# A change to a kernel

A Trainium2 kernel in Tile. Each change is traced through the code before it is run; then its result is given, and at the end why.

## The inputs

The reference program's inputs, by name, type and shape:

~~~text
x: float32 [16, 1024, 128]
adj: int32 [1024, 1024]
L0_gnn_Wq: float32 [128, 128]
L0_gnn_Wk: float32 [128, 128]
L0_gnn_Wv: float32 [128, 128]
L0_gnn_Wo: float32 [128, 128]
L0_gnn_bo: float32 [128]
L0_gnn_ln1_g: float32 [128]
L0_gnn_ln1_b: float32 [128]
L0_gnn_W1: float32 [128, 256]
L0_gnn_b1: float32 [256]
L0_gnn_W2: float32 [256, 128]
L0_gnn_b2: float32 [128]
L0_gnn_ln2_g: float32 [128]
L0_gnn_ln2_b: float32 [128]
L1_gnn_Wq: float32 [128, 128]
L1_gnn_Wk: float32 [128, 128]
L1_gnn_Wv: float32 [128, 128]
L1_gnn_Wo: float32 [128, 128]
L1_gnn_bo: float32 [128]
L1_gnn_ln1_g: float32 [128]
L1_gnn_ln1_b: float32 [128]
L1_gnn_W1: float32 [128, 256]
L1_gnn_b1: float32 [256]
L1_gnn_W2: float32 [256, 128]
L1_gnn_b2: float32 [128]
L1_gnn_ln2_g: float32 [128]
L1_gnn_ln2_b: float32 [128]
L2_gnn_Wq: float32 [128, 128]
L2_gnn_Wk: float32 [128, 128]
L2_gnn_Wv: float32 [128, 128]
L2_gnn_Wo: float32 [128, 128]
L2_gnn_bo: float32 [128]
L2_gnn_ln1_g: float32 [128]
L2_gnn_ln1_b: float32 [128]
L2_gnn_W1: float32 [128, 256]
L2_gnn_b1: float32 [256]
L2_gnn_W2: float32 [256, 128]
L2_gnn_b2: float32 [128]
L2_gnn_ln2_g: float32 [128]
L2_gnn_ln2_b: float32 [128]
L3_gnn_W: float32 [128, 128]
L3_gnn_a_src: float32 [128]
L3_gnn_a_dst: float32 [128]
L3_gnn_ln_gamma: float32 [128]
L3_gnn_ln_beta: float32 [128]
~~~

## The kernel

This version passes the check below. Parts that the changes do not touch are left out, as marked.

~~~python
from collections import deque
from contextlib import ExitStack, nullcontext
import concourse.bass as bass
import concourse.tile as tile
from concourse import mybir
from concourse.masks import make_identity
from concourse._compat import with_exitstack
F32 = mybir.dt.float32
F32R = mybir.dt.float32r
BF16 = mybir.dt.bfloat16
I32 = mybir.dt.int32
F8W = mybir.dt.float8e5
AF = mybir.ActivationFunctionType
OP = mybir.AluOpType
AX = mybir.AxisListType
P = 128
H = 8
HD = 16
G = 2
J = 4
SLOT = 32
EPS = 1e-5
MASKED = -1e30
FLOOR = -1e29
NEG_SLOPE = 0.2
SOON = 120
LANES = 4
FIRST = 1
AT = {"proj": (5, 7, 9, 11, 17, 19), "post": (13, 15, 17, 18, 19, 20, 21, 23, 23, 25, 27, 29, 31, 33, 37, 39)}
AT_FIRST = (12, 14, 16, 18, 20, 22)
T_AT = 25
STACK_AT = 24
AT_END = {3: (12, 21, 22, 24, 25, 26, 27, 28, 30, 31), 2: (8, 9, 13, 14, 15, 16, 17, 18, 20, 21)}
AHEAD = 4
BOTH_ON_DVE = (5, 6, 7, 13, 17, 22, 23, 24, 29, 30, 31)
TILES = {"w": 8, "x": LANES + 1, "last": 2}
BLOCKED = -57344.0
LOW_BITS = 507307272.0
HIGH_BITS = 1621981420.0
LAYER = ["Wq", "Wk", "Wv", "Wo", "bo", "ln1_g", "ln1_b", "W1", "b1", "W2", "b2", "ln2_g", "ln2_b"]
LAST = ["W", "a_src", "a_dst", "ln_gamma", "ln_beta"]
def rows_of(v, n=P):
    return bass.AP(tensor=v.tensor, offset=v.offset, ap=[[0, n], [1, v.shape[0]]])
def gnn_stack(tc: tile.TileContext, a: dict, out: bass.AP):
    nc = tc.nc
    with tc.tile_pool(name="flag", bufs=1) as fp:
        flag = fp.tile([1, 1], I32, name="flag")
        fast_path(tc, a, out, flag)
        bad = nc.values_load(flag[0:1, 0:1], min_val=0, max_val=1024)
        with tc.If(bad > 0):
            general_path(tc, a, out)
def load_layer(nc, queue, pool, a, l, names, raw=None):
    w = {}
    for n in names:
        src = a[f"L{l}_gnn_{n}"]
        if n in ("Wq", "Wk"):
            t = pool.tile([P, src.shape[1]], F32, name=f"{n}{l}")
            if raw is not None:
                queue.dma_start(raw[n], src)
                nc.vector.tensor_copy(t.rearrange("p (g j d) -> p j g d", g=G, j=J),
                                      raw[n].rearrange("p (j g d) -> p j g d", g=G, j=J))
            for g in range(G if raw is None else 0):
                queue.dma_start(t.rearrange("p (g j d) -> p g j d", g=G, j=J)[:, g],
                                src.rearrange("i (j g d) -> i g j d", g=G, j=J)[:, g])
        elif n == "b1":
            t = pool.tile([P, src.shape[0] // P], F32, name=f"{n}{l}")
            queue.dma_start(t, src.rearrange("(f p) -> p f", p=P))
        elif n == "W2":
            t = pool.tile([P, src.shape[0] // P, src.shape[1]], F32, name=f"{n}{l}")
            queue.dma_start(t, src.rearrange("(f p) d -> p f d", p=P))
        elif len(src.shape) == 2:
            t = pool.tile([P, src.shape[1]], F32, name=f"{n}{l}")
            queue.dma_start(t, src)
        else:
            t = pool.tile([P, src.shape[0]], F32, name=f"{n}{l}")
            queue.dma_start(t, rows_of(src))
        w[n] = t
    return w
def layer_norm(nc, work, half_neg, r, gain, bias):
    _, NT, D = r.shape
    st = work.tile([P, NT, 6], F32, tag="st", name="st", bufs=2)
    mv = work.tile([P, NT, 2], F32, tag="mv", name="mv", bufs=2)
    rs = work.tile([P, NT], F32, tag="rs", name="rs", bufs=2)
# ... lines 84 to 95 left out
def fast_path(ctx: ExitStack, tc: tile.TileContext, a: dict, out: bass.AP, flag):
    nc = tc.nc
    x_dram, adj = a["x"], a["adj"]
    B, N, D = x_dram.shape
    NT = N // P
    NH = N // 512
    L = 3
    FF = a["L0_gnn_W1"].shape[1]
    NF = FF // P
    const = ctx.enter_context(tc.tile_pool(name="const", bufs=1))
    work = ctx.enter_context(tc.tile_pool(name="work", bufs=1))
    psum = ctx.enter_context(tc.tile_pool(name="psum", bufs=1, space=bass.MemoryType.PSUM))
    dram = ctx.enter_context(tc.tile_pool(name="dram", bufs=1, space=bass.MemoryType.DRAM))
    def slot(dtype=F32):
        return psum.tile([P, N], dtype, tag="s", name="s", bufs=3)
    def bank():
        if head[0] or tail[0]:
            return slot()[:, :512]
        return psum.tile([P, 512], F32, tag="t", name="t", bufs=1)
    head, tail = [True], [False]
    def half_tile(name):
        return work.tile([P, 512], F32, tag="w", name=name, bufs=TILES["w"])
    def e_tile():
        return work.tile([P, J, 512], F32, tag="e", name="e", bufs=6)
    def tokens(v):
        return v.rearrange("(h j t e) d -> j e h t d", h=2, j=4, t=4)
    def load_x(b):
        t = work.tile([P, NT, D], F32, tag="x", name="x", bufs=TILES["x"])
        for j in range(4):
            queue = nc.scalar if b == 0 and j % 2 else nc.sync
            for h in range(2):
                queue.dma_start(t[j * SLOT:(j + 1) * SLOT, 4 * h:4 * h + 4], tokens(x_dram[b])[j][:, h])
        return t
    assert B % LANES == 0 and NT == 8 and D == H * HD == P and N == 2 * 512
    state = {("x", 0): load_x(0)}
    raw = {n: work.tile([P, D], F32, tag="row", name=n, bufs=2) for n in ("Wk", "Wq")}
    W = [load_layer(nc, nc.sync, const, a, 0, ("Wk", "Wq"), raw)]
    W[0].update(load_layer(nc, nc.scalar, const, a, 0, ("Wv", "bo")))
    def fetch(b):
        def run():
            state["x", b] = load_x(b)
        return run
    identf = const.tile([P, P], F32)
    make_identity(nc, identf)
    identb = const.tile([P, P], BF16)
    nc.vector.tensor_copy(identb, identf)
    half_neg = const.tile([P, NT], F32)
    nc.gpsimd.memset(half_neg, -0.5)
    ones = const.tile([P, 1], F32)
    nc.gpsimd.memset(ones, 1.0)
    blocked = const.tile([P, 1], F32)
    nc.gpsimd.memset(blocked, BLOCKED)
    chk = const.tile([P, 2, B * (L + 1)], F32)
    mask01 = const.tile([P, NT, N], F8W)
    mask_add = const.tile([P, NT, N], F8W)
    rows_in = []
    for t in range(NT):
        if t < 6:
            ai = work.tile([P, 2, N], I32, tag="e", name="ai", bufs=6)
            ai, ab = ai[:, 0], ai.bitcast(BF16)[:, 1, :N]
        else:
            ai = work.tile([P, N], I32, tag="Wk", name="ai", bufs=4)
            ab = work.tile([P, N], BF16, tag="Wq", name="ab", bufs=4)
        rows_in.append((ai, ab))
    def load_rows(ts):
        for t in ts:
            nc.sync.dma_start(rows_in[t][0], adj[t * P:(t + 1) * P, :])
    def neighbours(t):
        ai, ab = rows_in[t]
        nc.vector.tensor_scalar(ab, ai, 0.0, None, op0=OP.not_equal)
    def mask_rows(t):
        ab = rows_in[t][1]
        ps = slot(BF16)
        for k in range(NT):
            nc.tensor.transpose(ps[:, k * P:(k + 1) * P], ab[:, k * P:(k + 1) * P], identb)
        return ps
    def masks(t, ps):
        psv = ps.rearrange("p (k q) -> p k q", q=P)
        nc.vector.tensor_copy(mask01[:, :, t * P:(t + 1) * P], psv, saturate=False)
        nc.scalar.activation(mask_add[:, :, t * P:(t + 1) * P], psv, AF.Identity, scale=-BLOCKED, bias=blocked,
                             saturate=False)
    def norm_weights(queue, l):
        for n in ("ln1_g", "ln1_b", "ln2_g", "ln2_b"):
            t = const.tile([P, 1], F32, name=f"{n}c{l}")
            queue.dma_start(t, a[f"L{l}_gnn_{n}"].rearrange("(p o) -> p o", o=1))
            W[l][n + "c"] = t
    def add_bias(queue, n, l, m, k):
        t = work.tile([P, D], F32, tag="row", name="row", bufs=2)
        queue.dma_start(t, rows_of(a[f"L{l}_gnn_{n}"]))
        nc.gpsimd.tensor_add(W[k][m], W[k][m], t)
    def first_weights():
        W[0].update(load_layer(nc, nc.sync, const, a, 0, ("Wo", "b2", "W1", "b1", "W2", "ln1_g", "ln2_g")))
        norm_weights(nc.sync, 0)
    wl = {}
    w_nodes = const.tile([P, D + 2], F32)
    ln2_b_last = const.tile([P, D], F32)
    def other_weights():
        for l in range(1, L):
            W.append(load_layer(nc, nc.sync, const, a, l, [n for n in LAYER if n not in ("ln1_b", "ln2_b")]))
            norm_weights(nc.sync, l)
        nc.sync.dma_start(ln2_b_last, rows_of(a[f"L{L - 1}_gnn_ln2_b"]))
        for n in LAST:
            src = a[f"L3_gnn_{n}"]
            if n == "W":
                t = w_nodes[:, :D]
                nc.sync.dma_start(t, src)
            elif n in ("a_src", "a_dst"):
                t = const.tile([P, 1], F32, name=n)
                nc.sync.dma_start(t, src.rearrange("(p o) -> p o", o=1))
            else:
                t = const.tile([P, D], F32, name=n)
                nc.sync.dma_start(t, rows_of(src))
            wl[n] = t
    def biases():
        for l in range(L):
            if l:
                add_bias(nc.sync, "ln2_b", l - 1, "bo", l)
            add_bias(nc.sync, "ln1_b", l, "b2", l)
    def last_weights():
        a2 = const.tile([P, 2], F32)
        nc.vector.tensor_copy(a2[:, 0:1], wl["a_src"])
        nc.vector.tensor_copy(a2[:, 1:2], wl["a_dst"])
        ps = bank()
        nc.tensor.transpose(ps[:, :P], w_nodes[:, :D], identf)
        w3t = work.tile([P, P], F32, tag="row", name="w3t", bufs=2)
        nc.vector.tensor_copy(w3t, ps[:, :P])
        ps = bank()
        nc.tensor.matmul(ps[:, :2], w3t, a2, start=True, stop=True)
        nc.vector.tensor_copy(w_nodes[:, D:], ps[:, :2])
    def fold_norms():
        cols = bank()
        for l in range(L):
            b1, b2 = W[l]["ln1_bc"], W[l - 1]["ln2_bc"] if l else None
            parts = [(W[l]["W1"][:, f * P:(f + 1) * P], b1) for f in range(NF)]
            parts += [(W[l][n], b2) for n in ("Wq", "Wk", "Wv")] if l else []
            for i, (lhsT, rhs) in enumerate(parts):
                nc.tensor.matmul(cols[:, 8 * l + i:8 * l + i + 1], lhsT, rhs, start=True, stop=True)
            nc.vector.tensor_add(W[l]["b1"], W[l]["b1"], cols[:, 8 * l:8 * l + NF])
            nc.vector.tensor_scalar(W[l]["W1"], W[l]["W1"], W[l]["ln1_gc"], None, op0=OP.mult)
        full = []
        for l in range(1, L):
            for i, n in enumerate(("Wq", "Wk", "Wv")):
                t = const.tile([P, 1], F32, name=f"b{n}{l}")
                nc.vector.tensor_copy(t, cols[:, 8 * l + NF + i:8 * l + NF + i + 1])
                W[l]["b" + n] = t
                nc.vector.tensor_scalar(W[l][n], W[l][n], W[l - 1]["ln2_gc"], None, op0=OP.mult)
            t = work.tile([P, P], F32, tag="row", name="bvs", bufs=2)
            nc.vector.tensor_copy(t, W[l]["bWv"].to_broadcast([P, P]))
            full.append(t)
        ps = bank()
        for l in range(1, L):
            nc.tensor.matmul(ps[:, l * P:(l + 1) * P], full[l - 1], W[l]["Wo"], start=True, stop=True)
            nc.vector.tensor_add(W[l]["bo"], W[l]["bo"], ps[:, l * P:(l + 1) * P])
    v_bufs = []
    for i in range(2):
        t = const.tile([P, NT, H, HD + 1], F32, name=f"v{i}")
        nc.gpsimd.memset(t, 1.0)
        v_bufs.append(t)
    def soon():
        return nullcontext() if head[0] else tc.high_priority(offset=SOON)
    def xt_tile(name):
        return work.tile([P, 2, 512], F32, tag="xt", name=name, bufs=2)
    def transpose_half(dst, src, h, gain=None, bias=None):
        ps = bank()
        for t in range(4):
            nc.tensor.transpose(ps[:, t * P:(t + 1) * P], src[:, 4 * h + t, :], identf)
        dv, pv = dst.rearrange("p (j t e) -> p t j e", j=4, t=4), ps.rearrange("p (t j e) -> p t j e", j=4, t=4)
        with soon():
            if gain is None:
                nc.scalar.copy(dv, pv)
            else:
                nc.scalar.activation(dv, pv, AF.Identity, scale=gain, bias=bias)
    def send_half(src, h):
        xb = work.tile([P, 4, P], F32, tag="xb", name="xb", bufs=2)
        with tc.issue_after(behind["dve"]):
            nc.vector.transpose(xb.rearrange("p k (t e) -> p t k e", e=SLOT),
                                src[:, 4 * h:4 * h + 4, :].rearrange("p t (k e) -> p t k e", e=SLOT))
        d = dram.tile([P, 4, P], F32, tag="tr", name="tr", bufs=4)
        for j in range(4):
            nc.sync.dma_start(d.rearrange("(k e) j c -> e k j c", k=4)[:, :, j], xb[j * SLOT:(j + 1) * SLOT])
        return d
    def moved(dst, src):
        s = {}
        def send(h):
            def run():
                s[h] = send_half(src(), h)
            return run
        def get(h):
            def run():
                nc.sync.dma_start(dst()[:, h], s[h].rearrange("p j c -> p (j c)"))
            return run
        return [(1, f(h), "*") for h in range(2) for f in (send, get)]
    def by_columns(dst, lhsT, rhs, start=True, stop=True):
        for j in range(0, P, SLOT):
            cols = lhsT[:, j // SLOT, :] if len(lhsT.shape) == 3 else lhsT[:, j:j + SLOT]
            nc.tensor.matmul(dst[j:j + SLOT, :], cols, rhs, start=start, stop=stop)
    def by_slots(v):
        return v.rearrange("p (j t e) -> p t j e", j=4, t=4)
    def v3(ps):
        return ps.rearrange("p (t d) -> p t d", d=D)
    def rows(v, n=NT):
        return v[:, None, :].to_broadcast([P, n, D])
    def project(lhs, rhs, h, out, slots=True):
        ps = bank()
        for t in range(4):
            for f in range(len(lhs)):
                by_columns(ps[:, t * P:(t + 1) * P],
                           by_slots(lhs[f])[:, t] if slots else lhs[f][:, t * P:(t + 1) * P], rhs[f],
                           start=(f == 0), stop=(f == len(lhs) - 1))
        out(slice(4 * h, 4 * h + 4), ps)
    def with_stats(x):
        return (x, work.tile([P, NT, 6], F32, tag="st", name="st", bufs=4),
                work.tile([P, NT, 2], F32, tag="mv", name="mv", bufs=4))
    def stats(n, ts):
        z, st, mv = n
        for t in range(ts.start, ts.stop):
            nc.vector.bn_stats(st[:, t, :], z[:, t, :])
        for t in range(ts.start, ts.stop):
            nc.vector.bn_aggr(mv[:, t, :], st[:, t, :])
    def add_and_stats(n):
        def out(ts, ps):
            with soon():
                nc.vector.tensor_add(n[0][:, ts, :], v3(ps), n[0][:, ts, :])
            stats(n, ts)
        return out
    def normalise(n, ts):
        scalars(n, ts)
        subtract_scale(n, ts)
    def scalars(n, ts):
        mv = n[2]
        m, v = mv[:, ts, 0], mv[:, ts, 1]
        nc.gpsimd.tensor_scalar(m, m, -1.0, None, op0=OP.mult)
        nc.gpsimd.tensor_scalar(v, v, EPS, None, op0=OP.add)
        nc.gpsimd.tensor_tensor(v, v, half_neg[:, ts], OP.pow)
    def subtract_scale(n, ts):
        z, _, mv = n
        for t in range(ts.start, ts.stop):
            nc.gpsimd.tensor_scalar(z[:, t, :], z[:, t, :], mv[:, t, 0:1], mv[:, t, 1:2], op0=OP.add, op1=OP.mult)
    def scale_shift(z, gain, bias):
        n = z.shape[1]
        nc.gpsimd.tensor_mul(z, z, rows(gain, n))
        nc.gpsimd.tensor_add(z, z, rows(bias, n))
    checks = [0]
    def check_range(r):
        for k, op in enumerate((OP.min, OP.max)):
            nc.vector.tensor_reduce(chk[:, k, checks[0]:checks[0] + 1].bitcast(I32), r.bitcast(I32), AX.X, op)
        checks[0] += 1
    def proj_tasks(m):
        b, l = blocks[m]
        w = W[l]
        def split(n, h):
            def run():
                if h == 0:
                    state[n, m] = [work.tile([P, N], F32R, tag="hl", name=i, bufs=4) for i in ("hi", "lo")]
                hi, lo = state[n, m]
                c = slice(h * 512, (h + 1) * 512)
                ps = bank()
                by_columns(ps, w[n], state["xT", m][:, h])
                with soon():
                    if l == 0:
                        nc.scalar.copy(hi[:, c], ps)
                        low[now[0]] = nc.vector.tensor_sub(lo[:, c], ps, hi[:, c].bitcast(F32)).ins
                    else:
                        b = w["b" + n]
                        nc.scalar.activation(hi[:, c], ps, AF.Identity, scale=1.0, bias=b)
                        low[now[0]] = nc.vector.scalar_tensor_tensor(lo[:, c], ps, b, hi[:, c].bitcast(F32), op0=OP.add,
                                                                     op1=OP.subtract).ins
            return run
        def v(h):
            def out(ts, ps):
                with soon():
                    nc.scalar.copy(v_bufs[m % 2][:, ts].rearrange("p t h s -> p (t h) s")[:, :, :HD],
                                   ps.rearrange("p (m d) -> p m d", d=HD))
            def run():
                need_if(("xT", m))
                project([state["xT", m][:, h]], [w["Wv"]], h, out, slots=False)
            return run
        pieces = [v(0), v(1), split("Wk", 0), split("Wk", 1), split("Wq", 0), split("Wq", 1)]
        return [(2, f, "") for f in pieces]
    def transpose_x(m, by_dma=True):
        b, l = blocks[m]
        x, xT = state["x", b], xt_tile("xT")
        state["xT", m] = xT
        if by_dma:
            put(moved(lambda: xT, lambda: x), ("xT", m))
        else:
            for h in range(2):
                transpose_half(xT[:, h], x, h)
        def scale():
            with tc.issue_after(behind["pool"]) if by_dma else nullcontext():
                nc.gpsimd.tensor_mul(x, x, rows(W[l - 1]["ln2_g"]))
        def shift():
            with tc.issue_after(behind["pool"]) if by_dma else nullcontext():
                nc.gpsimd.tensor_add(x, x, rows(W[l]["bo"]))
        if by_dma:
            put(([(4, scale, "*")] if l else []) + [(4, shift, "*")], ("shifted", m))
        else:
            shift()
    behind, low = {}, {}
    def stack(m, g):
        for pp in range(2):
            for n, order in (("Wk", (0, 1, 0, 1)), ("Wq", (0, 0, 1, 1))):
                t = work.tile([P, N], F32R, tag=n, name=n, bufs=4)
                r0 = (g * J + 2 * pp) * HD
                for i, part in enumerate(order):
                    behind["stack"] = nc.sync.dma_start(t[i:P:4, :].bitcast(F32), state[n, m][part][r0:r0 + 2 * HD, :].bitcast(F32)).ins
                state[n, g, pp] = t
    def score_step(step):
        m, g, qh, kt = step
        e = e_tile()
        q0 = qh * 512
        for pp in range(2):
            q, k = state["Wq", g, pp], state["Wk", g, pp]
            ps = slot()
            for r in range(2):
# ... lines 411 to 428 left out
    def exponentials(n=None):
        while masked and (n is not None or masked[0][0] < 2 * step_no[0] - 1):
            _, ev = masked.pop(0)
            nc.scalar.activation(ev, ev, AF.Exp, scale=HD ** -0.5)
    def av_step(step, e, acc, first, last):
        m, g, qh, kt = step
        for j in range(J):
            nc.tensor.matmul(acc[j * SLOT:j * SLOT + HD + 1, :], v_bufs[m % 2][:, kt, 2 * j + g, :], e[:, j, :],
                             start=first, stop=last)
    def finish(g, qh, acc):
        def run():
            if g == 0 and qh == 0:
                state["A"] = work.tile([P, 2, 16, G, HD], F32, tag="A", name="A", bufs=1)
                state["recs"] = work.tile([P, G, 2, 16], F32, tag="recs", name="recs", bufs=2)
            tt = work.tile([P, 16, SLOT], F32, tag="tt", name="tt", bufs=1)
            with soon(), tc.issue_after(low[now[0] - 2]) if now[0] - 2 in low else nullcontext():
                nc.vector.transpose(tt.rearrange("p a b -> p (a b)"), acc)
            rec = state["recs"][:, g, qh, :]
            with soon():
                nc.vector.reciprocal(rec, tt[:, :, HD])
                nc.gpsimd.tensor_mul(state["A"][:, qh, :, g, :], tt[:, :, :HD],
                                     rec[:, :, None].to_broadcast([P, 16, HD]))
        return run
    def post_tasks(m, quick=False):
# ... lines 453 to 456 left out
        def gather(h):
            def run():
                s["aT", h] = half_tile("aT")
                nc.vector.transpose(s["aT", h], att[:, h].rearrange("p k g d -> p (k g d)"))
                if h == 1:
                    check_range(recs.rearrange("p g h k -> p (g h k)"))
            return run
        def out_proj(h):
            def run():
                if h == 0:
                    need_if(("shifted", m))
                    s["n1"] = with_stats(state["x", b])
                project([s["aT", h]], [w["Wo"]], h, add_and_stats(s["n1"]))
                normalise(s["n1"], slice(4 * h, 4 * h + 4))
            return run
        def x1t(h, alone=False):
            def run():
                x1 = s["n1"][0]
                if h == 0:
                    s["x1T"] = xt_tile("x1T")
                transpose_half(s["x1T"][:, h], x1, h)
                if alone:
                    scale_shift(x1[:, 4 * h:4 * h + 4, :], w["ln1_g"], w["b2"])
                elif h == 1:
                    scale_shift(x1, w["ln1_g"], w["b2"])
            return run
        def x1_by(op, v):
            def run():
                with tc.issue_after(behind["pool"]):
                    op(s["n1"][0], s["n1"][0], rows(w[v]))
            return run
        def normed(ts):
            def run():
                with tc.issue_after(behind["pool"]):
                    if ts.start == 0:
                        scalars(s["n2"], slice(0, NT))
                    subtract_scale(s["n2"], ts)
            return run
        def ffn1(f, h):
            def run():
                s["h", f, h] = half_tile("hT")
                ps = bank()
                by_columns(ps, w["W1"][:, f * P:(f + 1) * P], s["x1T"][:, h])
                with soon():
                    nc.scalar.activation(s["h", f, h], ps, AF.Relu, bias=w["b1"][:, f:f + 1], scale=1.0)
            return run
        def ffn2(h, alone=False):
            def run():
                if h == 0:
                    s["n2"] = with_stats(state["x", b])
                project([s["h", f, h] for f in range(NF)], [w["W2"][:, f, :] for f in range(NF)], h,
                        add_and_stats(s["n2"]))
                if alone:
                    normalise(s["n2"], slice(4 * h, 4 * h + 4))
            return run
        def both():
            with tc.issue_after(behind["dve"]):
                gather(0)()
                gather(1)()
        def x1():
            return s["n1"][0]
        def x1T():
            if "x1T" not in s:
                s["x1T"] = xt_tile("x1T")
            return s["x1T"]
        together = [(6, both, "+w +w *"), (1, out_proj(0), "-w"), (1, out_proj(1), "-w")]
        if quick:
            together += [(5, x1t(0), ""), (1, x1t(1), "")]
        else:
            together += moved(x1T, x1)
            scaled = [(2, x1_by(nc.gpsimd.tensor_mul, "ln1_g"), "*"), (2, x1_by(nc.gpsimd.tensor_add, "b2"), "*")]
        products = [(1, ffn1(f, h), "+w") for h in range(2) for f in range(2)]
        together += products if quick else scaled[:1] + products[:1] + scaled[1:] + products[1:]
        together += [(1, ffn2(0, quick), "-w -w"), (1, ffn2(1, quick), "-w -w")]
        if not quick:
            together += [(2, normed(slice(0, 4)), "*"), (2, normed(slice(4, NT)), "*")]
        alone = [[(1, gather(h), "+w"), (1, out_proj(h), "-w"), (3, x1t(h, True), ""), (1, ffn1(0, h), "+w"),
                  (1, ffn1(1, h), "+w"), (1, ffn2(h, True), "-w -w")] for h in range(2)]
        return together, alone
    g_rows = const.tile([P, N], F32R)
    h_rows = const.tile([P, 512], F32R)
    def last_tasks(b):
        s = {}
        g0 = 32 * (b % 2)
        def xt(h):
            def run():
                w = W[L - 1]
                if h == 0:
                    s["col"] = work.tile([P, 4, NT], F32, tag="col", name="col", bufs=2)
                    s["hd"] = [work.tile([P, 4, D + 1], F32, tag="w", name="hd", bufs=TILES["w"]) for _ in range(2)]
                    s["n"] = with_stats(state["x", b])
                s["xT", h] = half_tile("xT")
                transpose_half(s["xT", h], state["x", b], h, w["ln2_gc"], w["ln2_bc"])
                if h == 1:
                    scale_shift(state["x", b], w["ln2_g"], ln2_b_last)
            return run
        def nodes(t0, t1):
            def run():
                col, ts = s["col"], slice(t0, t1)
                halves = [slice(max(t0, 4 * h), min(t1, 4 * h + 4)) for h in range(2)]
                halves = [(c, s["hd"][c.start // 4][:, c.start % 4:(c.stop - 1) % 4 + 1, :])
                          for c in halves if c.start < c.stop]
                ps = bank()
                for t in range(t0, t1):
                    by_columns(ps[:, (t - t0) * (D + 2):(t - t0 + 1) * (D + 2)],
                               s["xT", t // 4][:, t % 4 * P:(t % 4 + 1) * P], w_nodes)
                pv = ps[:, :(t1 - t0) * (D + 2)].rearrange("p (t d) -> p t d", d=D + 2)
                with soon():
                    nc.scalar.activation(col[:, 2, ts], pv[:, :, D + 1], AF.Exp, scale=NEG_SLOPE)
                    nc.scalar.activation(col[:, 0:2, ts].rearrange("p c t -> p t c"), pv[:, :, D:], AF.Exp,
                                         scale=1 - NEG_SLOPE)
                    for c, hd in halves:
                        nc.vector.tensor_mul(hd[:, :, :D], pv[:, c.start - t0:c.stop - t0, :D],
                                             col[:, 2, c, None].to_broadcast([P, c.stop - c.start, D]))
                for c, hd in halves:
                    nc.scalar.copy(hd[:, :, D], col[:, 2, c])
            return run
        def rows_gh():
            ps = bank()[:2 * NT, :P]
            nc.tensor.transpose(ps, s["col"][:, 0:2, :].rearrange("p c t -> p (c t)"), identf)
            parts = work.tile([2 * NT, 2, P], F32R, tag="parts", name="parts", bufs=1)
            with soon():
                nc.scalar.copy(parts[:, 0, :], ps)
                nc.vector.tensor_sub(parts[:, 1, :], ps, parts[:, 0, :].bitcast(F32))
            s["parts"] = parts
        def send_rows():
            parts = s["parts"]
            for r in range(2):
                queue = nc.scalar if r and b == B - 1 else nc.sync
                for i in range(4):
                    row = 64 * r + g0 + i
                    queue.dma_start(g_rows[row:row + 1, :].bitcast(F32), parts[:NT, i // 2, :].bitcast(F32))
                    queue.dma_start(h_rows[row:row + 1, :].bitcast(F32),
                                    parts[NT + 4 * r:NT + 4 * r + 4, i % 2, :].bitcast(F32))
        def edges(u):
            def run():
                e = s["e", u] = e_tile().rearrange("p j (c q) -> p (j c) q", q=256)
                half = slice(u // 2 * 512, u // 2 * 512 + 512)
                def queries(v):
                    return v.rearrange("p (j q) -> p j q", j=4)[..., u % 2 * 64:u % 2 * 64 + 64]
                for c in range(2):
                    ps = slot()
                    for i in range(2):
                        for r in range(2):
                            row = slice(64 * r + g0, 64 * r + g0 + 4)
                            nc.tensor.matmul(ps[:, (2 * r + i) * 256:(2 * r + i + 1) * 256],
                                             h_rows[row, (2 * i + c) * P:(2 * i + c + 1) * P],
                                             queries(g_rows[row, half]), start=True, stop=True)
                    for i in range(4):
                        nc.vector.scalar_tensor_tensor(e[:, c + 2 * i, :], ps[:, i * 256:(i + 1) * 256], 1.0,
                                                       queries(mask01[:, c + 2 * i, half]), op0=OP.max, op1=OP.mult)
            return run
        def aggregate(u):
            def run():
                e, ps = s["e", u], bank()
                for i in range(2):
                    for t in range(NT):
                        by_columns(ps[:, i * (D + 1):(i + 1) * (D + 1)],
                                   e[:, t, :].rearrange("p (j i e) -> p i j e", j=4, i=2)[:, i],
                                   s["hd"][t // 4][:, t % 4, :], start=(t == 0), stop=(t == NT - 1))
                pv = ps[:, :2 * (D + 1)].rearrange("p (i d) -> p i d", d=D + 1)
                nc.vector.reciprocal(s["col"][:, 3, 2 * u:2 * u + 2], pv[:, :, D])
                for i in range(2):
                    t = 2 * u + i
                    nc.vector.scalar_tensor_tensor(s["n"][0][:, t, :], pv[:, i, :D], s["col"][:, 3, t:t + 1],
                                                   state["x", b][:, t, :], op0=OP.mult, op1=OP.add)
                stats(s["n"], slice(2 * u, 2 * u + 2))
                if u % 2:
                    normalise(s["n"], slice(2 * u - 2, 2 * u + 2))
                if u == 3:
                    check_range(s["col"].rearrange("p c t -> p (c t)"))
            return run
        def end():
            y = s["n"][0]
            for h in range(2):
                scale_shift(y[:, 4 * h:4 * h + 4, :], wl["ln_gamma"], wl["ln_beta"])
        def store():
            y = s["n"][0]
            for h in range(2):
                queue = nc.scalar if h and b == B - 1 else nc.sync
                for j in range(4):
                    queue.dma_start(tokens(out[b])[j][:, h], y[j * SLOT:(j + 1) * SLOT, 4 * h:4 * h + 4, :])
        def two(f, g):
            def run():
                f()
                g()
            return run
# ... lines 644 to 648 left out
    chains = []
    done = {("fetch", b) for b in range(2)}
    now = [0]
    free = dict(TILES)
    free["x"] -= 2
    def put(tasks, mark, chain=None, first=False, table=None):
        if chain is None:
            chain = {"due": now[0], "queue": deque()}
            chains.insert(0 if first else len(chains), chain)
        for n, task in enumerate(tasks):
            at = now[0] // (4 * NT) * 4 * NT + (table or AT[mark[0]])[n] if mark[0] in AT else None
            chain["queue"].append(task + (mark if n == len(tasks) - 1 else None, at))
        return chain
    def take(chain):
        _, f, tiles, mark, _ = chain["queue"][0]
        if any(free[t[1:]] == 0 for t in tiles.split() if t[0] == "+"):
            return False
        chain["queue"].popleft()
        f()
        for t in tiles.replace("*", "").split():
            free[t[1:]] += -1 if t[0] == "+" else 1
        done.add(mark)
        chain["due"] = now[0]
        if not chain["queue"]:
            chains.remove(chain)
        return True
    def is_due(chain):
        gap, at = chain["queue"][0][0], chain["queue"][0][4]
        return now[0] >= (chain["due"] + gap if at is None else at)
    def piece():
        used = False
        for chain in list(chains):
            while chain["queue"] and is_due(chain):
                alone = "*" not in chain["queue"][0][2]
                if used and alone or not take(chain):
                    break
                used = used or alone
    def need(mark):
        while mark not in done:
            first = next(c for c in chains if any(q[3] == mark for q in c["queue"]))
            assert take(first) or any(take(c) for c in list(chains) if c is not first)
    def need_if(mark):
        if any(q[3] == mark for c in chains for q in c["queue"]):
            need(mark)
    with tc.manual_schedule(engines={mybir.EngineType.PE, mybir.EngineType.Activation, mybir.EngineType.DVE,
                                     mybir.EngineType.SP}):
        load_rows(range(4))
        transpose_x(0, by_dma=False)
        put(proj_tasks(0), ("proj", 0))
        need(("proj", 0))
        low.clear()
# ... lines 700 to 702 left out
        ps = {}
# ... lines 704 to 710 left out
    sums = psum.tile([P, 512], F32, tag="acc", name="acc", bufs=1)
    nc.vector.memset(sums, 0.0)
    waiting = deque()
# ... lines 714 to 716 left out
    def av_due(n):
        for item in [w for w in waiting if w[2] <= n]:
# ... lines 719 to 742 left out
            elif g == G - 1 and qh == 1:
                post = post_tasks(m, len(blocks) - m in AT_END)[0]
                chain = put(post[:1], ("attn", b, l))
                put(post[1:], ("post", b, l), chain, table=AT_END.get(len(blocks) - m))
                last_attn.append(("attn", b, l))
                if l == L - 1:
                    put(last_tasks(b), ("last", b), chain)
    def source(m):
        b, l = blocks[m]
        return ("post", b, l - 1) if l else ("fetch", b)
    n = 0
    with tc.manual_schedule(engines={mybir.EngineType.PE, mybir.EngineType.Activation, mybir.EngineType.SP}):
        for m, (b, l) in enumerate(blocks):
            order = [(g, qh) for g in range(G) for qh in range(2)]
            if m in (0, len(blocks) - 1):
                order.sort(key=lambda x: x[1])
            for at, (g, qh, kt) in enumerate((g, qh, kt) for g, qh in order for kt in range(NT)):
                now[0] = n
                if at == (6 if m == 0 else 1):
                    stack(m, 1)
                if n == 6:
                    with tc.issue_after(behind["stack"]):
                        first_weights()
                        other_weights()
                if n == 20:
                    with tc.issue_after(behind["pool"]):
                        biases()
                if n == 40:
                    with tc.issue_after(behind["dve"]):
                        last_weights()
                        fold_norms()
                if at == 0 and m + 2 < len(blocks) and blocks[m + 2][1] == 0:
                    put([(0, fetch(blocks[m + 2][0]), "+x")], ("fetch", blocks[m + 2][0]))
                if m + 1 < len(blocks):
                    if at == (2 if m == 0 else 0) and ("xT", m + 1) not in state:
                        need(source(m + 1))
                        transpose_x(m + 1)
                    if at == T_AT and m + 2 < len(blocks) and source(m + 2) in done:
                        transpose_x(m + 2)
                    if at == (6 if m == 0 else 0):
                        put(proj_tasks(m + 1), ("proj", m + 1), first=True, table=AT_FIRST if m == 0 else None)
                    if at == (24 if m == 0 else STACK_AT):
                        need(("proj", m + 1))
                        stack(m + 1, 0)
                step = m, g, qh, kt
                if FIRST <= n < FIRST + 4:
                    with tc.manual_schedule(engines={mybir.EngineType.DVE}):
                        e = score_step(step)
                        neighbours(4 + n - FIRST)
                        masks(4 + n - FIRST, mask_rows(4 + n - FIRST))
                else:
                    e = score_step(step)
                waiting.append((step, e, n + AHEAD))
                av_due(n)
                piece()
# ... lines 798 to 809 left out
    ext = const.tile([P, 2], F32)
# ... lines 811 to 813 left out
    bad = const.tile([P, 2], F32)
    nc.vector.tensor_scalar(bad[:, 0:1], ei[:, 0:1], LOW_BITS, None, op0=OP.is_lt)
    nc.vector.tensor_scalar(bad[:, 1:2], ei[:, 1:2], HIGH_BITS, None, op0=OP.is_gt)
    ps = bank()
    nc.tensor.matmul(ps[:1, :2], ones, bad, start=True, stop=True)
    both = const.tile([1, 2], F32)
# ... lines 820 to 822 left out
def general_path(ctx: ExitStack, tc: tile.TileContext, a: dict, out: bass.AP):
    nc = tc.nc
    x_dram, adj = a["x"], a["adj"]
    B, N, D = x_dram.shape
    NT = N // P
    NH = N // 512
    L = 3
    NF = a["L0_gnn_W1"].shape[1] // P
    const = ctx.enter_context(tc.tile_pool(name="gconst", bufs=1))
    work = ctx.enter_context(tc.tile_pool(name="gwork", bufs=1))
    psum = ctx.enter_context(tc.tile_pool(name="gpsum", bufs=1, space=bass.MemoryType.PSUM))
    def slot():
        return psum.tile([P, N], F32, tag="s", name="s", bufs=3)
    def w4(name="w4"):
        return work.tile([P, N], F32, tag="w4", name=name, bufs=6)
    identf = const.tile([P, P], F32)
    make_identity(nc, identf)
    half_neg = const.tile([P, NT], F32)
    nc.gpsimd.memset(half_neg, -0.5)
    W = [load_layer(nc, nc.scalar, const, a, l, [n for n in LAYER if n not in ("Wq", "Wk")]) for l in range(L)]
    for l in range(L):
        for n in ("Wq", "Wk"):
            t = const.tile([P, H, SLOT], F32, name=f"{n}{l}")
# ... lines 846 to 849 left out
    for n in LAST:
        src = a[f"L3_gnn_{n}"]
        if n == "W":
            t = const.tile([P, D], F32, name="W3")
            nc.scalar.dma_start(t, src)
        elif n in ("a_src", "a_dst"):
            t = const.tile([P, 1], F32, name=n)
            nc.scalar.dma_start(t, src.rearrange("(p o) -> p o", o=1))
        else:
            t = const.tile([P, D], F32, name=n)
            nc.scalar.dma_start(t, rows_of(src))
        wl[n] = t
    a_dst_all = const.tile([P, P], F32)
    nc.vector.tensor_copy(a_dst_all, wl["a_dst"].to_broadcast([P, P]))
    mask = const.tile([P, NT, N], BF16)
    for t in range(NT):
        ai = work.tile([P, N], I32, tag="w4", name="ai", bufs=6)
        nc.sync.dma_start(ai, adj[t * P:(t + 1) * P, :])
        nc.vector.tensor_scalar(mask[:, t, :], ai, 0.0, MASKED, op0=OP.is_equal, op1=OP.mult)
    def transposed(src, name):
        ps = slot()
        for t in range(NT):
            nc.tensor.transpose(ps[:, t * P:(t + 1) * P], src[:, t, :], identf)
        dst = w4(name)
        nc.scalar.copy(dst, ps)
        return dst
    def v3(ps):
        return ps.rearrange("p (t d) -> p t d", d=D)
    def add_row(r, v):
        nc.gpsimd.tensor_add(r, r, v[:, None, :].to_broadcast([P, NT, D]))
    def exp_tile(src, t, scale):
        e = work.tile([P, N], F32, tag="e", name="e", bufs=3)
        mx = work.tile([P, 3], F32, tag="mx", name="mx", bufs=4)
        nc.vector.tensor_tensor_reduce(e, src, mask[:, t, :], 1.0, FLOOR, OP.add, OP.max, mx[:, 0:1])
        nc.vector.tensor_scalar(mx[:, 1:2], mx[:, 0:1], -scale, None, op0=OP.mult)
        nc.scalar.activation(e, e, AF.Exp, bias=mx[:, 1:2], scale=scale, accum_out=mx[:, 2:3])
        ps = slot()
        for c in range(NT):
            nc.tensor.transpose(ps[:, c * P:(c + 1) * P], e[:, c * P:(c + 1) * P], identf)
        eT = work.tile([P, N], F32, tag="eT", name="eT", bufs=2)
        nc.scalar.copy(eT, ps)
        return eT, mx[:, 2:3]
    def layer(l, x):
        w = W[l]
        xT = transposed(x, "xT")
        qk = {}
        for n in ("Wq", "Wk"):
            for g in range(2):
# ... lines 898 to 901 left out
                t = work.tile([P, N], F32, tag="qk", name="qk", bufs=4)
                nc.scalar.copy(t, ps)
                qk[n, g] = t
        ps = slot()
        for t in range(NT):
            nc.tensor.matmul(ps[:, t * P:(t + 1) * P], xT[:, t * P:(t + 1) * P], w["Wv"],
                             start=True, stop=True)
        v = work.tile([P, NT, D], F32, tag="v", name="v", bufs=1)
        nc.scalar.copy(v, v3(ps))
        add_row(x, w["bo"])
        attn = work.tile([P, NT, D], F32, tag="attn", name="attn", bufs=1)
        for t in range(NT):
            for h in range(H):
# ... lines 915 to 921 left out
                acc = psum.tile([P, 512], F32, tag="acc", name="acc", bufs=2)
# ... lines 923 to 925 left out
                rec = work.tile([P, 1], F32, tag="rec", name="rec", bufs=2)
# ... lines 927 to 929 left out
        ps = slot()
        for t in range(NT):
            nc.tensor.matmul(ps[:, t * P:(t + 1) * P], aT[:, t * P:(t + 1) * P], w["Wo"],
                             start=True, stop=True)
        x1 = work.tile([P, NT, D], F32, tag="x1", name="x1", bufs=1)
# ... lines 935 to 942 left out
                nc.tensor.matmul(ps[:, h * 512:(h + 1) * 512], w["W1"][:, f * P:(f + 1) * P],
                                 x1T[:, h * 512:(h + 1) * 512], start=True, stop=True)
# ... lines 945 to 947 left out
        ps = slot()
# ... lines 949 to 954 left out
    def last(x):
        xT = transposed(x, "xT")
        ps = slot()
        for h in range(NH):
            nc.tensor.matmul(ps[:, h * 512:(h + 1) * 512], wl["W"], xT[:, h * 512:(h + 1) * 512],
                             start=True, stop=True)
        hT = w4("hT3")
        nc.vector.tensor_copy(hT, ps)
        ps = slot()
        for t in range(NT):
            nc.tensor.matmul(ps[:, t * P:(t + 1) * P], xT[:, t * P:(t + 1) * P], wl["W"],
                             start=True, stop=True)
        hh = work.tile([P, NT, D], F32, tag="v", name="h", bufs=1)
        nc.scalar.copy(hh, v3(ps))
        ps = slot()
        for t in range(NT):
            nc.tensor.matmul(ps[:, t:t + 1], hT[:, t * P:(t + 1) * P], wl["a_src"], start=True, stop=True)
        si = work.tile([P, 2, NT], F32, tag="si", name="si", bufs=1)
        nc.vector.tensor_copy(si[:, 0, :], ps[:, :NT])
        nc.vector.tensor_scalar(si[:, 1, :], si[:, 0, :], NEG_SLOPE, None, op0=OP.mult)
        ps = slot()
# ... lines 976 to 980 left out
        y = work.tile([P, NT, D], F32, tag="x1", name="y", bufs=1)
        for t in range(NT):
# ... lines 983 to 986 left out
            acc = psum.tile([P, 512], F32, tag="acc", name="acc", bufs=2)
# ... lines 988 to 990 left out
            rec = work.tile([P, 1], F32, tag="rec", name="rec", bufs=2)
# ... lines 992 to 996 left out
    with tc.For_i(0, B, 1) as b:
        x = work.tile([P, NT, D], F32, tag="x", name="x", bufs=1)
# ... lines 999 to 1003 left out
_INS = ["x", "adj"] + [f"L{l}_gnn_{n}" for l in range(3) for n in LAYER] + [f"L3_gnn_{n}" for n in LAST]
def kernel(**inputs):
# ... lines 1006 to 1012 left out
    for name in _INS:
        v = _np.ascontiguousarray(inputs[name])
        arrays[f"in_{name}_dram"] = v
        args[name] = nc.dram_tensor(f"in_{name}_dram", v.shape, _mybir.dt.from_np(v.dtype),
                                    kind="ExternalInput").ap()
    shape = inputs["x"].shape
    out = nc.dram_tensor("out_0_dram", shape, _mybir.dt.float32, kind="ExternalOutput").ap()
# ... lines 1020 to 1024 left out
~~~

## The check

Each version is built for the chip and then run in the instruction-level simulator with its race detector on. The run must end, and the outputs must be finite and agree with the reference within bounds. A version can fail by a data race, a semaphore race, a deadlock, NaN or inf, wrong values, a read of memory that it has not written, or a refusal by the build. The simulator fills memory that was never written with NaN and refuses most reads of bytes that still belong to an earlier tile. Tile gives a tile its slot at its first write; tiles of one tag take their slots in the order in which the code first writes them, while other ready work may be reordered; a deadlock over slots is found when the kernel is built. The race detector takes semaphore waits and drains, with what follows from them, as order. Queue order serves between TensorE's matmuls and transposes, except in the row-tile case below; on another engine it does not order a compute instruction's write after an earlier compute instruction's read, whatever the distance. It also counts as data races, when nothing orders them, two engines on one PSUM bank and 32-partition quadrant, reads included; two matmuls from different row tiles of one tiling mode into one bank and quadrant; and two Pool instructions in which different Q7 cores both read or both write the same 16 partitions, the cores being counted from each operand's start partition. A wait on an engine's compute instruction covers its earlier compute instructions. Most reads of SBUF or PSUM bytes last written under another tensor's name are refused, padding included.

## Change 1, to the kernel above

~~~diff
--- before.py
+++ after.py
@@ -26,13 +26,13 @@
 SOON = 120
 LANES = 4
 FIRST = 1
-AT = {"proj": (5, 7, 9, 11, 17, 19), "post": (13, 15, 17, 18, 19, 20, 21, 23, 23, 25, 27, 29, 31, 33, 37, 39)}
+AT = {"proj": (5, 7, 9, 11, 17, 19), "post": (13, 15, 17, 18, 21, 22, 22, 23, 24, 25, 27, 29, 31, 35, 38, 40)}
 AT_FIRST = (12, 14, 16, 18, 20, 22)
-T_AT = 25
+T_AT = 22
 STACK_AT = 24
 AT_END = {3: (12, 21, 22, 24, 25, 26, 27, 28, 30, 31), 2: (8, 9, 13, 14, 15, 16, 17, 18, 20, 21)}
 AHEAD = 4
-BOTH_ON_DVE = (5, 6, 7, 13, 17, 22, 23, 24, 29, 30, 31)
+BOTH_ON_DVE = (2, 6, 7, 8, 17, 21, 23, 25, 26, 29, 30)
 TILES = {"w": 8, "x": LANES + 1, "last": 2}
 BLOCKED = -57344.0
 LOW_BITS = 507307272.0
@@ -189,10 +189,11 @@
     wl = {}
     w_nodes = const.tile([P, D + 2], F32)
     ln2_b_last = const.tile([P, D], F32)
-    def other_weights():
-        for l in range(1, L):
+    def other_weights(l):
+        if l < L:
             W.append(load_layer(nc, nc.sync, const, a, l, [n for n in LAYER if n not in ("ln1_b", "ln2_b")]))
             norm_weights(nc.sync, l)
+            return
         nc.sync.dma_start(ln2_b_last, rows_of(a[f"L{L - 1}_gnn_ln2_b"]))
         for n in LAST:
             src = a[f"L3_gnn_{n}"]
@@ -206,46 +207,53 @@
                 t = const.tile([P, D], F32, name=n)
                 nc.sync.dma_start(t, rows_of(src))
             wl[n] = t
-    def biases():
-        for l in range(L):
-            if l:
-                add_bias(nc.sync, "ln2_b", l - 1, "bo", l)
-            add_bias(nc.sync, "ln1_b", l, "b2", l)
-    def last_weights():
-        a2 = const.tile([P, 2], F32)
+    def biases(l):
+        if l:
+            add_bias(nc.sync, "ln2_b", l - 1, "bo", l)
+        add_bias(nc.sync, "ln1_b", l, "b2", l)
+    def last_weights(a2):
         nc.vector.tensor_copy(a2[:, 0:1], wl["a_src"])
         nc.vector.tensor_copy(a2[:, 1:2], wl["a_dst"])
         ps = bank()
         nc.tensor.transpose(ps[:, :P], w_nodes[:, :D], identf)
         w3t = work.tile([P, P], F32, tag="row", name="w3t", bufs=2)
         nc.vector.tensor_copy(w3t, ps[:, :P])
+        return w3t
+    def last_columns(a2, w3t):
         ps = bank()
         nc.tensor.matmul(ps[:, :2], w3t, a2, start=True, stop=True)
         nc.vector.tensor_copy(w_nodes[:, D:], ps[:, :2])
-    def fold_norms():
-        cols = bank()
-        for l in range(L):
-            b1, b2 = W[l]["ln1_bc"], W[l - 1]["ln2_bc"] if l else None
-            parts = [(W[l]["W1"][:, f * P:(f + 1) * P], b1) for f in range(NF)]
-            parts += [(W[l][n], b2) for n in ("Wq", "Wk", "Wv")] if l else []
-            for i, (lhsT, rhs) in enumerate(parts):
-                nc.tensor.matmul(cols[:, 8 * l + i:8 * l + i + 1], lhsT, rhs, start=True, stop=True)
-            nc.vector.tensor_add(W[l]["b1"], W[l]["b1"], cols[:, 8 * l:8 * l + NF])
-            nc.vector.tensor_scalar(W[l]["W1"], W[l]["W1"], W[l]["ln1_gc"], None, op0=OP.mult)
-        full = []
-        for l in range(1, L):
-            for i, n in enumerate(("Wq", "Wk", "Wv")):
-                t = const.tile([P, 1], F32, name=f"b{n}{l}")
-                nc.vector.tensor_copy(t, cols[:, 8 * l + NF + i:8 * l + NF + i + 1])
-                W[l]["b" + n] = t
-                nc.vector.tensor_scalar(W[l][n], W[l][n], W[l - 1]["ln2_gc"], None, op0=OP.mult)
-            t = work.tile([P, P], F32, tag="row", name="bvs", bufs=2)
-            nc.vector.tensor_copy(t, W[l]["bWv"].to_broadcast([P, P]))
-            full.append(t)
+    def fold_norms(l):
+        w, cols = W[l], bank()
+        b1, b2 = w["ln1_bc"], W[l - 1]["ln2_bc"] if l else None
+        parts = [(w["W1"][:, f * P:(f + 1) * P], b1) for f in range(NF)]
+        parts += [(w[n], b2) for n in ("Wq", "Wk", "Wv")] if l else []
+        for i, (lhsT, rhs) in enumerate(parts):
+            nc.tensor.matmul(cols[:, i:i + 1], lhsT, rhs, start=True, stop=True)
+        nc.vector.tensor_add(w["b1"], w["b1"], cols[:, :NF])
+        if l:
+            t = const.tile([P, 3], F32, name=f"bqkv{l}")
+            nc.vector.tensor_copy(t, cols[:, NF:NF + 3])
+            w["bWq"], w["bWk"], w["bWv"] = t[:, 0:1], t[:, 1:2], t[:, 2:3]
+        nc.vector.tensor_scalar(w["W1"], w["W1"], w["ln1_gc"], None, op0=OP.mult)
+        for n in ("Wq", "Wk", "Wv") if l else ():
+            nc.vector.tensor_scalar(w[n], w[n], W[l - 1]["ln2_gc"], None, op0=OP.mult)
+        if l:
+            w["bvs"] = work.tile([P, P], F32, tag="row", name="bvs", bufs=2)
+            nc.vector.tensor_copy(w["bvs"], w["bWv"].to_broadcast([P, P]))
+    def fold_bias(l):
         ps = bank()
-        for l in range(1, L):
-            nc.tensor.matmul(ps[:, l * P:(l + 1) * P], full[l - 1], W[l]["Wo"], start=True, stop=True)
-            nc.vector.tensor_add(W[l]["bo"], W[l]["bo"], ps[:, l * P:(l + 1) * P])
+        nc.tensor.matmul(ps[:, :P], W[l]["bvs"], W[l]["Wo"], start=True, stop=True)
+        nc.vector.tensor_add(W[l]["bo"], W[l]["bo"], ps[:, :P])
+    def at_last():
+        a2 = const.tile([P, 2], F32)
+        w3t = []
+        return [lambda: w3t.append(last_weights(a2)), lambda: last_columns(a2, w3t.pop())]
+    parts_of_last = at_last()
+    setup = {8: [first_weights, lambda: other_weights(1)], 20: [lambda: biases(0)], 40: [lambda: other_weights(2)],
+             42: [lambda: other_weights(L)], 44: [lambda: fold_norms(0)], 56: [lambda: biases(1)], 58: [lambda: biases(2)],
+             72: parts_of_last[:1], 74: parts_of_last[1:], 76: [lambda: fold_norms(1)], 78: [lambda: fold_bias(1)],
+             80: [lambda: fold_norms(2)], 82: [lambda: fold_bias(2)]}
     v_bufs = []
     for i in range(2):
         t = const.tile([P, NT, H, HD + 1], F32, name=f"v{i}")
@@ -284,7 +292,7 @@
             def run():
                 nc.sync.dma_start(dst()[:, h], s[h].rearrange("p j c -> p (j c)"))
             return run
-        return [(1, f(h), "*") for h in range(2) for f in (send, get)]
+        return [(2, send(0), "*"), (1, get(0), "*"), (3, send(1), "*"), (1, get(1), "*")]
     def by_columns(dst, lhsT, rhs, start=True, stop=True):
         for j in range(0, P, SLOT):
             cols = lhsT[:, j // SLOT, :] if len(lhsT.shape) == 3 else lhsT[:, j:j + SLOT]
@@ -388,7 +396,7 @@
             with tc.issue_after(behind["pool"]) if by_dma else nullcontext():
                 nc.gpsimd.tensor_add(x, x, rows(W[l]["bo"]))
         if by_dma:
-            put(([(4, scale, "*")] if l else []) + [(4, shift, "*")], ("shifted", m))
+            put(([(6, scale, "*")] if l else []) + [(2 if l else 6, shift, "*")], ("shifted", m))
         else:
             shift()
     behind, low = {}, {}
@@ -522,14 +530,14 @@
         together = [(6, both, "+w +w *"), (1, out_proj(0), "-w"), (1, out_proj(1), "-w")]
         if quick:
             together += [(5, x1t(0), ""), (1, x1t(1), "")]
+            together += [(1, ffn1(f, h), "+w") for h in range(2) for f in range(2)]
+            together += [(1, ffn2(0, True), "-w -w"), (1, ffn2(1, True), "-w -w")]
         else:
             together += moved(x1T, x1)
-            scaled = [(2, x1_by(nc.gpsimd.tensor_mul, "ln1_g"), "*"), (2, x1_by(nc.gpsimd.tensor_add, "b2"), "*")]
-        products = [(1, ffn1(f, h), "+w") for h in range(2) for f in range(2)]
-        together += products if quick else scaled[:1] + products[:1] + scaled[1:] + products[1:]
-        together += [(1, ffn2(0, quick), "-w -w"), (1, ffn2(1, quick), "-w -w")]
-        if not quick:
-            together += [(2, normed(slice(0, 4)), "*"), (2, normed(slice(4, NT)), "*")]
+            together += [(0, x1_by(nc.gpsimd.tensor_mul, "ln1_g"), "*"), (1, ffn1(0, 0), "+w"),
+                         (0, x1_by(nc.gpsimd.tensor_add, "b2"), "*"), (1, ffn1(1, 0), "+w"), (2, ffn1(0, 1), "+w"),
+                         (1, ffn1(1, 1), "+w"), (1, ffn2(0), "-w -w"), (1, ffn2(1), "-w -w"),
+                         (3, normed(slice(0, 4)), "*"), (2, normed(slice(4, NT)), "*")]
         alone = [[(1, gather(h), "+w"), (1, out_proj(h), "-w"), (3, x1t(h, True), ""), (1, ffn1(0, h), "+w"),
                   (1, ffn1(1, h), "+w"), (1, ffn2(h, True), "-w -w")] for h in range(2)]
         return together, alone
@@ -674,10 +682,10 @@
         return True
     def is_due(chain):
         gap, at = chain["queue"][0][0], chain["queue"][0][4]
-        return now[0] >= (chain["due"] + gap if at is None else at)
+        return now[0] >= max(chain["due"] + gap, at or 0)
     def piece():
         used = False
-        for chain in list(chains):
+        for chain in sorted(chains, key=lambda c: c["queue"][0][4] is None):
             while chain["queue"] and is_due(chain):
                 alone = "*" not in chain["queue"][0][2]
                 if used and alone or not take(chain):
@@ -758,23 +766,14 @@
                 order.sort(key=lambda x: x[1])
             for at, (g, qh, kt) in enumerate((g, qh, kt) for g, qh in order for kt in range(NT)):
                 now[0] = n
-                if at == (6 if m == 0 else 1):
+                if at == (0 if m == 0 else 1):
                     stack(m, 1)
-                if n == 6:
-                    with tc.issue_after(behind["stack"]):
-                        first_weights()
-                        other_weights()
-                if n == 20:
-                    with tc.issue_after(behind["pool"]):
-                        biases()
-                if n == 40:
-                    with tc.issue_after(behind["dve"]):
-                        last_weights()
-                        fold_norms()
+                for run in setup.get(n, ()):
+                    run()
                 if at == 0 and m + 2 < len(blocks) and blocks[m + 2][1] == 0:
                     put([(0, fetch(blocks[m + 2][0]), "+x")], ("fetch", blocks[m + 2][0]))
                 if m + 1 < len(blocks):
-                    if at == (2 if m == 0 else 0) and ("xT", m + 1) not in state:
+                    if at == (1 if m == 0 else 0) and ("xT", m + 1) not in state:
                         need(source(m + 1))
                         transpose_x(m + 1)
                     if at == T_AT and m + 2 < len(blocks) and source(m + 2) in done:
~~~

### Trace

1. The diff, hunk by hunk.
- Constants: new times in `AT["post"]`, `T_AT` 25 to 22, another `BOTH_ON_DVE`.
- `other_weights(l)`, `biases(l)`, `last_weights(a2)`, `last_columns`, `fold_norms(l)`, `fold_bias(l)`: the setup work is cut into pieces. It touches tag "row" (2 buffers), `bank()` in PSUM, the `W[l]` tiles and a new const tile `bqkv{l}` of [P, 3].
- `setup`: a table of the steps at which pieces run, 8 to 82.
- `moved`, `transpose_x`: other gaps between tasks.
- `post_tasks`: the list is written out separately for the quick and the long case.
- `is_due`, `piece`: a task waits for both its gap and its time, and chains are sorted.
- Main loop: `stack(0, 1)` moves from at 6 to at 0; setup runs from the table without `issue_after`; `transpose_x(1)` moves from at 2 to at 1.

2. Setup order. Each block has G * 2 * NT = 32 steps. `first_weights` and `other_weights(1)` run at n=8, so W has length 2; `other_weights(2)` at 40 appends W[2]. `biases(0)` at 20 reads `W[0]["b2"]`, loaded at 8. `biases(1)` at 56 adds into `W[1]["bo"]` and `W[1]["b2"]`, loaded at 8. `biases(2)` at 58 uses tiles loaded at 40. `parts_of_last` at 72 reads `wl["a_src"]` and `w_nodes[:, :D]`, loaded at 42. Every source is loaded before its use, and Tile tracks the tile dependencies that the removed `issue_after` did not itself create.

3. Is layer 0 folded before its first use? The last step of block 0 is n=31, and `n + AHEAD` is 35, so the post chain is put around 35. Its time base is 32, and `ffn1(0, 0)` is the eighth entry of `post[1:]`: 13, 15, 17, 18, 21, 22, 22, 23, hence 55 or later. `fold_norms(0)` is at 44. It reads W1 raw in the matmuls, then scales it, as before. That closes for layer 0. For layer 1 the block list is left out, so the first layer-1 block cannot be read off; with four lanes it would be block 4, put from n=86 on, after 78.

4. Tag "row", two slots. Order of first writes: raw tiles, one row at 20, two at 56, two at 58, w3t at 72, bvs1 at 76, bvs2 at 80. w3t is last read at 74 and bvs1 at 78, so each new tile finds a slot whose last reader stands earlier in the code. No cycle here.

5. `bqkv{l}` is written by `tensor_copy` from `cols[:, NF:NF + 3]`, columns the matmuls wrote for l > 0 with `parts` of NF + 3 entries. The slices `t[:, 0:1]` and so on are [P, 1] fp32 operands, legal as bias and as scalar. In PSUM each one-column matmul carries its own start and none accumulates across matmuls, so clearing the bank's bits does not lose data; the Trainium skill's PSUM page says that `first_mm` clears bits, not data. Closed.

6. `stack(0, 1)` at n=0. It writes four tiles: for each pp one of tag "Wk" and one of tag "Wq", each tag with `bufs=4`. Who else uses these tags? In `rows_in`, for t=6 and 7: `ai = work.tile([P, N], I32, tag="Wk", ...)` and `ab = work.tile([P, N], BF16, tag="Wq", ...)`. A slot is given at the first write, so the position of the writes in the code matters, not the `tile()` calls.

7. First writes of tag "Wq" by hand, old code. `score_step` at n=0 has g=0 and reads `state["Wq", 0, pp]`, so a stack for (0, 0) precedes the loop, in the part left out around `low.clear()`; it takes two slots. The loop runs `neighbours(4 + n - FIRST)` for n=1 to 4, so t=4, 5, 6, 7; `ab` of t=6 is written at n=3 and of t=7 at n=4, taking slots three and four. At n=6, `stack(0, 1)` needs two slots and reuses those of the two `ab` tiles, whose readers, the transposes in `mask_rows(6)` and `mask_rows(7)`, stand at n=3 and 4. Consistent with a passing run.

8. The same in the new code. (0, 0) takes two slots; at n=0 `stack(0, 1)` takes the other two. At n=3 `neighbours(6)` is the fifth first write of the tag and needs the release of a (0, 0) tile. When are those last read? For m=0 `order.sort(key=lambda x: x[1])` gives (0,0), (1,0), (0,1), (1,1): g=0 is scored at steps 0 to 7 and again at 16 to 23. The release waits for score matmuls at step 23 on TensorE.

9. Can TensorE reach step 23? The outer `tc.manual_schedule` holds PE in code order. At n=3 `masks(6, mask_rows(6))` puts eight transposes of `ab` on PE. They wait for `neighbours(6)`, which waits for the slot, which waits for PE matmuls at steps 16 to 23, which stand behind those transposes. That is a cycle. The (0, 1) tiles do not free it either: g=1 is scored at steps 8 to 15 and 24 to 31, also behind n=3 on PE.

10. Could `ab` take its slot before `stack(0, 1)`? Tiles of one tag are first written in code order, and SP is in manual order as well. Tag "Wk" closes the remaining way out: if `ai` for 6 and 7 is loaded early (the call is in left-out lines), it shares four slots with the (0, 0) tiles. Then the first Wk tile of `stack(0, 1)` waits for `neighbours(6)` to read `ai`; that instruction writes `ab`, whose slot comes after the Wq tiles of the same stack. If `ai` is loaded later, the "Wk" slots are also full from n=0. Either way the Wq cycle of step 9 stands.

11. The remaining places. `transpose_x(1)` at at=1 needs `source(1)`, a fetch already in `done` if block 1 is (1, 0); `behind["pool"]` is set in left-out lines. `is_due` with `max` delays tasks only; `need` ignores times. `sorted(chains, ...)` reads `c["queue"][0]`, and empty chains are removed by `take`. `T_AT` comes two steps before `STACK_AT`. No earlier fault shows in these.

12. Weighing. The setup pieces come in a sound order with their producers first. The early `stack(0, 1)` fills all four "Wq" slots before `ab` of t=6 is written, and PE's fixed order places that tile's transposes ahead of the matmuls that would free a slot. This holds on every schedule and is met while slots are assigned. Forecast: a slot deadlock, found when the kernel is built.

Verdict before the run: it deadlocks (chance of passing: 5 in 100).

### Result

The version deadlocked.

~~~text
DeadlockException: Deadlock detected!
Tile Wk_300 (needed by I-301, InstDMACopy from kernel.py::409) is waiting for a slot of tag 'Wk' (without tag= or offset=, a tile's tag is its name) of pool 'work' (bufs=4); all of that tag's slots are held by Wk_214, Wk_224, ai_113, ai_115.
If the tiles on a line above must be live at the same time, raise bufs= for their tag or give some of them another tag.
  line 1019, in kernel: with _tile.TileContext(nc) as tc:
~~~

## Trying a fix

Step 10, early-load branch: Wk_300 is the first "Wk" tile of stack(0, 1); its four slots hold Wk_214, Wk_224, ai_113 and ai_115. Both ai tiles wait on neighbours(6) and (7), whose ab writes follow that stack's "Wq" tiles. The stack must follow step 4.

~~~diff
--- before.py
+++ after.py
@@ -767,5 +767,5 @@
             for at, (g, qh, kt) in enumerate((g, qh, kt) for g, qh in order for kt in range(NT)):
                 now[0] = n
-                if at == (0 if m == 0 else 1):
+                if at == (5 if m == 0 else 1):
                     stack(m, 1)
                 for run in setup.get(n, ()):
~~~

At step 5 the mask work of tiles 6 and 7 stands earlier in the code, so two slots each of "Wk" and "Wq" come free without the stack. Group 1 is first scored at step 8, after the stack. No tile or space is added. The new gaps, setup pieces and x transposes ran behind the deadlock untested; by hand their producers come first, so a hidden second fault is the main risk. Chance of passing: 82 in 100.

The patched version passed the check.

The run confirms that `stack(0, 1)` at step 5 clears the slot ring and that the rest of change 1 passes with it; the patched version was not run on a chip. The patch cures the fault for the check and gives up five steps of the earlier start. By the code, steps 6 to 8 also lie between the last `ab` write and the first score of group 1. "must follow step 4" holds for the present tags and slot counts.

## Why change 1 failed

The deciding rule, code-order first writes and a slot deadlock found at build time, is stated with the check. The link that completes the wait is in `stack`: it writes Wk before Wq for each `pp`, and SP is in `manual_schedule`, so its later tiles stay behind a blocked "Wk" write. Before the change `stack(0, 1)` stood at n=6, after both `ai` readers at n=3 and n=4.

On a chip. The build stops while the instructions are being ordered, so no program exists and nothing reaches a chip.

The trace in hindsight. The forecast was right. Steps 6, 7 and 10 decided it, and the early-load branch of step 10 holds the reported wait.

Step 8, "at n=0 `stack(0, 1)` takes the other two", is false: the first Wk tile of that stack got no slot, and the Wq writes follow it on SP, so the stack held no Wq slot. Step 12, "fills all four "Wq" slots", is false likewise: the stop is at "Wk".

The Wq ring through PE in step 9 was not reached. Step 10 left open whether `ai` is loaded early; the two `ai` holders settle that it is. Step 3 on block 4 and step 11 on `behind["pool"]` rested on left-out lines. The patched version keeps the lines they concern and passed, which shows no fault there but does not recount their numbers.

To carry over. When a write into a shared tag is moved earlier on a queue held in code order, list the tiles that hold each of the tag's slots at the new place, and check that enough of them are released by readers that do not wait, through any tag or queue, for the moved writes or for what stands behind them.
